# A change to a kernel

A Trainium2 kernel in raw Bass. Each change is traced through the code before it is run; then its result is given, and at the end why.

## The inputs

The reference program's inputs, by name, type and shape:

~~~text
L0_attn_x: float32 [4, 512, 256]
L0_attn_pre_norm_w: float32 [256]
L0_attn_w_a: float32 [256, 256]
L0_attn_w_i: float32 [256, 256]
L0_attn_w_v: float32 [256, 256]
L0_attn_out_proj_w: float32 [256, 256]
L0_attn_decay_bias: float32 [256]
L0_attn_ffn_norm_w: float32 [256]
L0_attn_w_gate_up: float32 [256, 2048]
L0_attn_w_down: float32 [1024, 256]
L0_ffn_w_router: float32 [256, 8]
L0_ffn_w_fc: float32 [8, 256, 256]
L0_ffn_w_proj: float32 [8, 256, 256]
~~~

## The kernel

This version passes the check below. Parts that the changes do not touch are left out, as marked.

~~~python
import concourse.bass as bass
from concourse import mybir
from contextlib import ExitStack
ALU = mybir.AluOpType
ACT = mybir.ActivationFunctionType
F32 = mybir.dt.float32
F32R = mybir.dt.float32r
F16 = mybir.dt.float16
BF16 = mybir.dt.bfloat16
I32 = mybir.dt.int32
U32 = mybir.dt.uint32
AX = mybir.AxisListType
P = 128
# ... lines 14 to 17 left out
GAIN_MIN = 1e-4
LOW = -3.0e38
KB = 1024
class Chain:
    def __init__(self, eng, sem):
        self.eng, self.sem, self.n = eng, sem, 0
    def step(self, ins):
        ins.then_inc(self.sem, 1)
        self.n += 1
        self.eng.wait_ge(self.sem, self.n)
def recurrent_moe_block(nc, x, pre_norm_w, w_a, w_i, w_v, out_proj_w, decay_bias, ffn_norm_w,
                        w_gate_up, w_down, w_router, w_fc, w_proj, out):
    B, S, D = x.shape
    E = w_router.shape[1]
    FF = w_down.shape[0]
    K = D // P
    J = S // P
    T = B * J
# ... lines 36 to 41 left out
    NB = (TOP * T * P - E) // P + E
# ... lines 43 to 49 left out
    with ExitStack() as ctx:
        def sem(name):
            return ctx.enter_context(nc.semaphore(name))
# ... lines 53 to 56 left out
        def room(size):
            at = top[0]
# ... lines 59 to 62 left out
        def put(name, shape, dt=F32, at=None):
            size = SIZE[dt]
            for n in shape[1:]:
                size *= n
            at = room(size) if at is None else at
            return nc.alloc_sbuf_tensor_at(name, shape, dt, offset=ORIGIN + at)
        pre_w, ffn_w, bias = put("pre_w", [P, K]), put("ffn_w", [P, K]), put("bias", [P, K])
        ident, ones = put("ident", [P, P]), put("ones", [P, P])
        before, ones_bf = put("before", [P, P], BF16), put("ones_bf", [P, P], BF16)
# ... lines 72 to 80 left out
        stats, mv = put("stats", [P, T, 6]), put("mv", [P, T, 2])
        tv, rn1, nb1, negm = put("tv", [P, T]), put("rn1", [P, T]), put("nb1", [P, T]), put("negm", [P, T])
# ... lines 83 to 96 left out
        Wpj_hi_at, Wpj_lo_at = room(16 * KB), room(16 * KB)
        Wpj = halves("Wpj", [P, E, K, D], Wpj_hi_at, Wpj_lo_at)
        Waiv_at = Wpj_lo_at
        Waiv = halves("Waiv", [P, K, 3 * D], Waiv_at, Waiv_at + 6 * KB)
        Wo = put("Wo", [P, K, D])
        hT = [(put(f"hT{u}_hi", [P, K, S], F32R, at), put(f"hT{u}_lo", [P, K, S], F32R, at + 4 * KB))
              for u, at in enumerate((Wpj_hi_at, Wpj_hi_at + 8 * KB))]
        slot_at = [room(8 * KB) for _ in range(3)]
        dec = [put(f"dec{b}", [P, K, S], F32, slot_at[b % 3]) for b in range(B)]
        gi = [put(f"gi{b}", [P, K, S], F32, slot_at[b % 3] + 4 * KB) for b in range(B)]
        cum_at = room(4 * KB)
        cum = put("cum", [P, K, S], F32, cum_at)
        X = [put(f"X{b}", [P, J, D]) for b in range(B)]
        h2T_at = [room(8 * KB), slot_at[1]]
        h2T = [(put(f"h2T{u}_hi", [P, K, S], F32R, at), put(f"h2T{u}_lo", [P, K, S], F32R, at + 4 * KB))
# ... lines 112 to 119 stand in the diff
        moe_at = room(20 * KB - 256)
        at_lane = put("at_lane", [P, TOP * T, P], F16, moe_at)
        zero = put("zero", [P, ROW], F32, moe_at)
        id_block = put("id_block", [P, TOP * T, NB + 1], F16, moe_at + 8 * KB)
        h2_first = put("h2_first", [P, J, D], F32, moe_at + 8 * KB + 2560)
        junk_first = put("junk_first", [P, J, D], BF16, moe_at + 8 * KB + 2560)
        over = [moe_at + 12 * KB + 2560]
        def small(name, shape, dt=F32):
# ... lines 128 to 130 left out
            at = over[0]
            over[0] = (at + size + 31) // 32 * 32
            return put(name, shape, dt, at)
# ... lines 134 to 146 left out
        assert over[0] <= moe_at + 20 * KB - 256
        over = [Wpj_lo_at + 12 * KB]
        at_block = small("at_block", [P, TOP * T, NB + 1], F16)
        past, expert_f = small("past", [P, NB + 1, E]), small("expert_f", [P, NB + 1])
        assert over[0] <= Wpj_lo_at + 16 * KB
# ... lines 152 to 156 left out
        yb = [small(f"yb{u}", [P, D]) for u in range(YB)]
        assert over[0] <= moe_at + 20 * KB - 256
        h2 = [h2_first] + [put("h2", [P, J, D], F32, cum_at)] * (B - 1)
        junk = [junk_first] + [put("junk", [P, J, D], BF16, cum_at)] * (B - 1)
        ps = ctx.enter_context(nc.psum_tensor("ps", [P, 8, 512], F32))
# ... lines 162 to 168 stand in the diff
        xT_done, hT_hi, hT_split, xhT_copied = sem("xT_done"), sem("hT_hi"), sem("hT_split"), sem("xhT_copied")
        logit_done, logit_copied = sem("logit_done"), sem("logit_copied")
        q2_ready, q_ready = sem("q2_ready"), sem("q_ready")
        zero_row, zero_stored = sem("zero_row"), sem("zero_stored")
        x_copied = sem("x_copied")
        aiv_done, a_ready, ig_ready, iv_ready = sem("aiv_done"), sem("a_ready"), sem("ig_ready"), sem("iv_ready")
        square_ready, sqrt_ready, signal_ready, rec_ready = (sem("square_ready"), sem("sqrt_ready"),
                                                             sem("signal_ready"), sem("rec_ready"))
        o_done, x1_done, ssq_ready, rn2_ready = sem("o_done"), sem("x1_done"), sem("ssq_ready"), sem("rn2_ready")
        h2_ready, h2T_done, h2T_hi, h2T_split = sem("h2_ready"), sem("h2T_done"), sem("h2T_hi"), sem("h2T_split")
        gap_ready, prob_ready, w_tok_ready, w_tok_stored = (sem("gap_ready"), sem("prob_ready"), sem("w_tok_ready"),
                                                            sem("w_tok_stored"))
        both_ready, count_done, count_taken = sem("both_ready"), sem("count_done"), sem("count_taken")
        block_ready, lane_ready = sem("block_ready"), sem("lane_ready")
        slots_done, routed, experts_ready = sem("slots_done"), sem("routed"), sem("experts_ready")
        g_done, u_done, sg_ready, gu_ready = sem("g_done"), sem("u_done"), sem("sg_ready"), sem("gu_ready")
        gu_hi, gu_split, down_done, down_added = sem("gu_hi"), sem("gu_split"), sem("down_done"), sem("down_added")
        gu_split_pool = sem("gu_split_pool")
        acc_added = [sem(f"acc_added{b}") for b in range(B)]
        xg_loaded = [sem(f"xg_loaded{u}") for u in range(XG)]
        t1_done, xg_hi, xg_split = sem("t1_done"), sem("xg_hi"), sem("xg_split")
        fc_done, relu_done, act_ready = sem("fc_done"), sem("relu_done"), sem("act_ready")
        t2_done, a_hi, a_split = sem("t2_done"), sem("a_hi"), sem("a_split")
        pj_done, p_ready, y_ready = sem("pj_done"), sem("p_ready"), sem("y_ready")
        y_added = [sem(f"y_added{u}") for u in range(2)]
        out_ready, out_stored = sem("out_ready"), sem("out_stored")
        def rows(w):
            return w.rearrange("(k p) n -> p k n", p=P)
        pieces = []
# ... lines 198 to 205 left out
        FFN_FIRST, FFN_ALL = 6, len(pieces)
# ... lines 207 to 210 left out
        ALL = len(pieces)
        UNDER_SCAN, UNDER_ROUTING = ALL - 4, ALL - 1
        w_loaded = [sem(f"w_loaded{n}") for n in range(ALL)]
        TX, LOGIT = 0, 7
        T1, T2, FC, PJ = 2, 3, 6, 7
        DOWN = 4
# ... lines 217 to 220 left out
        FIRST = 4
# ... lines 222 to 233 left out
        def gu_bank(d):
            if d < FIRST:
                return 2 * ((d + 1) % 2)
            return 0 if d <= LAST else 2 * ((d - LAST) % 2)
# ... lines 238 to 288 left out
        def _(pe):
# ... lines 290 to 294 left out
            def transpose_tokens(src, bank, done):
                for k in range(K):
                    for j in range(J):
                        last = nc.tensor.transpose(ps[:, bank + k, j * P:(j + 1) * P],
# ... lines 299 to 305 left out
            def logits(c):
                pe.wait_ge(xhT_copied, c + 1)
                if c == 0:
                    pe.wait_ge(router_loaded, 16)
                for j in range(J):
                    t = J * c + j
                    for k in range(K):
                        last = nc.tensor.matmul(ps[:, LOGIT, t * E:(t + 1) * E], xhT[c % 2][:, k, j * P:(j + 1) * P],
                                                Wr[:, k, :], start=k == 0, stop=k == K - 1)
                last.then_inc(logit_done, 1)
            def aiv(b, n):
                what, r = n // 2, n % 2
                if n == 0:
                    pe.wait_ge(hT_split, K * (b + 1))
                    if b == 0:
                        pe.wait_ge(w_lo, 3)
                p = 6 * b + n - 5
                if p >= 0:
                    pe.wait_ge(*rec_taken(p // 6, p % 6))
                if (b, n) == (B - 1, 1):
                    pe.wait_ge(count_taken, 1)
                col = what * D + r * P
                for m, (l, h) in enumerate(PRODUCTS):
                    for k in range(K):
                        last = product(ps[:, rec_bank(b, n), :], Waiv[l][:, k, col:col + P], hT[b % 2][h][:, k, :],
                                       m + k == 0, m == 2 and k == K - 1)
                last.then_inc(aiv_done, 1)
            def output_projection(b, side):
# ... lines 334 to 340 left out
                for j in (2 * side, 2 * side + 1):
                    for k in range(K):
                        last = nc.tensor.matmul(ps[:, side, (j % 2) * D:(j % 2 + 1) * D],
                                                dec[b][:, k, j * P:(j + 1) * P], Wo[:, k, :], start=k == 0, stop=k == K - 1)
                last.then_inc(o_done, 1)
            def transpose_h2(b, k):
                if k == 0:
                    pe.wait_ge(h2_ready, b + 1)
                    if b == 0:
                        pe.wait_ge(x1_done, J)
                    else:
                        pe.wait_ge(*[(gu_ready, d + 1) for d in TURN if TURN[d] == b][0])
                for j in range(J):
                    last = nc.tensor.transpose(ps[:, k, j * P:(j + 1) * P], h2[b][:, j, k * P:(k + 1) * P], ident[:, :])
                last.then_inc(h2T_done, 1)
            def count():
# ... lines 357 to 360 left out
                nc.tensor.matmul(ps[:, 7, 0:E * T], ones_bf[:, :], bothv, start=True, stop=True).then_inc(count_done, 1)
            def slots():
                pe.wait_ge(a_ready, K * B)
                for k in range(TOP):
                    pe.wait_ge(block_ready, k + 1)
                    pe.wait_ge(lane_ready, 2 * k + 2)
                    for n in range(k * T, (k + 1) * T):
                        last = nc.tensor.matmul(ps[:, 6, 0:NB + 1], at_lane[:, n, :], id_block[:, n, :],
                                                start=n == 0, stop=n == TOP * T - 1)
                last.then_inc(slots_done, 1)
            def gate_up(d, side, part=None):
                b, m = divmod(d, M)
                if side == 0 and part in (None, 0):
                    if m == 0:
                        pe.wait_ge(h2T_split, K * (b + 1))
                    if b == 0 and m in (0, 4):
                        pe.wait_ge(w_lo, FFN_FIRST if m == 0 else FFN_ALL)
                    if d == 0:
                        pe.wait_ge(ig_ready, K * B)
                    if d - 1 in PROJECT:
                        pe.wait_ge(x1_done, J * (PROJECT[d - 1] + 1))
# ... lines 382 to 389 left out
                lo, hi = (0, len(steps)) if part is None else (3 * part, 3 * part + 3)
                for n in range(lo, hi):
                    l, h, k = steps[n]
                    last = product(ps[:, gu_bank(d) + side, :], Wgu[l][:, k, col:col + P], h2T[b % 2][h][:, k, :],
                                   n == 0, n == len(steps) - 1, part is not None)
                if hi == len(steps):
                    last.then_inc(g_done if side == 0 else u_done, 1)
            def down(d, js=range(J)):
                b, m = divmod(d, M)
                if js[0] == 0:
# ... lines 400 to 402 left out
                    if m == 0 and b == 0:
                        pe.wait_ge(iv_ready, K * B)
                for j in js:
                    for n, (l, h) in enumerate(PRODUCTS):
                        last = product(ps[:, DOWN + j // 2, (j % 2) * D:(j % 2 + 1) * D],
                                       guT[d % 2][l][:, j * P:(j + 1) * P], Wd[h][:, m, :],
                                       m == 0 and j % 2 == 0 and n == 0, m == M - 1 and n == 2, True)
                if js[-1] == J - 1:
                    last.then_inc(down_done, 1)
# ... lines 412 to 415 left out
            for n in range(4):
                aiv(0, n)
            transpose_x(1)
            aiv(0, 4)
            aiv(0, 5)
            logits(0)
# ... lines 422 to 453 stand in the diff
            expert = {}
            def load_experts(i):
                n = min(XG, NB - i)
                regs = sets[i // XG % 2][:n]
                pe.reg_load(regs, expert_u[0:1, i:i + n])
                for v, reg in enumerate(regs):
                    expert[i + v] = pe.snap(reg, min_val=0, max_val=E - 1)
            def block_transpose(bank, src, done):
                for k in range(K):
                    last = nc.tensor.transpose(ps[:, bank, k * P:(k + 1) * P], src[:, k * P:(k + 1) * P], ident[:, :])
                last.then_inc(done, 1)
            def layer(bank, lhs, w, v, done):
                for n, (l, h) in enumerate(PRODUCTS):
                    for k in range(K):
                        last = product(ps[:, bank, 0:D], lhs[l][:, k, :], w[h][:, v, k, :],
                                       n + k == 0, n == 2 and k == K - 1)
                last.then_inc(done, 1)
            def expert_in(i):
                if i < NB:
                    pe.wait_ge(xg_loaded[i % XG], 16 * (i // XG + 1))
                    if i:
                        pe.wait_ge(xg_split, i)
                    else:
                        pe.wait_ge(gu_ready, FIRST - 1)
# ... lines 478 to 484 stand in the diff
                    else:
                        pe.wait_ge(count_taken, 1)
                    layer(PJ, aT[i % 2], Wpj, expert[i - 2], pj_done)
            def expert_out(i):
                if 0 <= i - 1 < NB:
                    pe.wait_ge(act_ready, i)
                    if i - 1:
                        pe.wait_ge(a_split, i - 1)
                    block_transpose(T2, act_e[(i - 1) % 2], t2_done)
                if i < NB:
                    pe.wait_ge(xg_split, i + 1)
                    if i:
# ... lines 497 to 503 stand in the diff
                    mine = blocks_of(d)
                    for v, i in enumerate(mine):
                        if i % XG == 0:
                            load_experts(i)
# ... lines 508 to 543 left out
        def _(act):
            A = nc.scalar
            def weights_hi(n):
                if n == UNDER_SCAN:
                    act.wait_ge(aiv_done, 6 * B)
                act.wait_ge(w_loaded[n], 16)
                A.activation(pieces[n][1][0], pieces[n][1][2], ACT.Copy).then_inc(w_hi, 1)
            def normalise_x(c):
                act.wait_ge(rstd_ready, c + 1)
                for j in range(J):
                    t = J * c + j
                    last = A.activation(X[c][:, j, :], X[c][:, j, :], ACT.Identity, scale=rn1[:, t:t + 1],
                                        bias=nb1[:, t:t + 1])
                last.then_inc(xh_ready, 1)
            def store_xh(c):
                act.wait_ge(xh_ready, c + 1)
                act.dma_start(xh_t[c], X[c][:, :, :]).then_inc(xh_stored[c], 16)
            def split_h(c):
                act.wait_ge(xT_done, c + 1)
                if c == 0:
                    act.wait_ge(small_loaded, 48)
                if c >= 2:
                    act.wait_ge(aiv_done, 6 * (c - 1))
                for k in range(K):
                    A.activation(hT[c % 2][0][:, k, :], ps[:, TX + k, :], ACT.Copy,
                                 scale=pre_w[:, k:k + 1]).then_inc(hT_hi, 1)
            def copy_xh(c):
                act.wait_ge(hT_split, K * (c + 1))
                if c >= 2:
                    act.wait_ge(logit_done, c - 1)
                A.activation(xhT[c % 2][:, :, :], ps[:, TX:TX + 2, :], ACT.Copy).then_inc(xhT_copied, 1)
            def decay(b, r):
                act.wait_ge(aiv_done, 6 * b + r + 1)
                if b == 3:
                    act.wait_ge(o_done, 2)
                A.activation(dec[b][:, r, :], ps[:, rec_bank(b, r), :], ACT.Sigmoid, bias=bias[:, r:r + 1]).then_inc(a_ready, 1)
                act.wait_ge(a_ready, K * b + r + 1)
# ... lines 581 to 595 stand in the diff
                    act.wait_ge(x1_done, J * b + j + 1)
                    last = A.activation(junk[b][:, j, :], X[b][:, j, :], ACT.Square, accum_out=ssq[:, J * b + j:J * b + j + 1])
                last.then_inc(ssq_ready, 1)
            def normalise(b):
                act.wait_ge(rn2_ready, b + 1)
                for j in range(J):
                    last = A.activation(h2[b][:, j, :], X[b][:, j, :], ACT.Copy, scale=rn2[:, J * b + j:J * b + j + 1])
                last.then_inc(h2_ready, 1)
            def split_h2(b):
                if b >= 2:
                    act.wait_ge(u_done, M * (b - 1))
                for k in range(K):
                    act.wait_ge(h2T_done, K * b + k + 1)
                    A.activation(h2T[b % 2][0][:, k, :], ps[:, k, :], ACT.Copy,
                                 scale=ffn_w[:, k:k + 1]).then_inc(h2T_hi, 1)
            def probabilities():
                act.wait_ge(gap_ready, 1)
                for k, sign in enumerate((1.0, -1.0)):
                    A.activation(prob[:, k, :], gap[:, :], ACT.Sigmoid, scale=sign).then_inc(prob_ready, 1)
            def gate(d):
                act.wait_ge(g_done, d + 1)
# ... lines 617 to 630 stand in the diff
                act.wait_ge(t1_done, i + 1)
                if i >= 2:
                    act.wait_ge(fc_done, i - 1)
                A.activation(xgT[i % 2][0][:, :, :].rearrange(flat), ps[:, T1, 0:D], ACT.Copy).then_inc(xg_hi, 1)
            def block_y(i):
# ... lines 636 to 639 left out
                A.activation(yb[i % YB][:, :], ps[:, PJ, 0:D], ACT.Copy,
                             scale=p_slot[:, i % 4:i % 4 + 1]).then_inc(y_ready, 1)
            def block_middle(i):
# ... lines 643 to 645 left out
                A.activation(aT[i % 2][0][:, :, :].rearrange(flat), ps[:, T2, 0:D], ACT.Copy).then_inc(a_hi, 1)
            def block_relu(i):
# ... lines 648 to 650 left out
                A.activation(act_e[i % 2][:, :], ps[:, FC, 0:D], ACT.Relu).then_inc(relu_done, 1)
# ... lines 652 to 655 left out
            for n in range(3):
                weights_hi(n)
            normalise_x(0)
            store_xh(0)
            normalise_x(1)
            split_h(0)
            copy_xh(0)
# ... lines 663 to 675 stand in the diff
            copy_xh(2)
            store_xh(3)
            input_gate(1, 0)
# ... lines 679 to 704 stand in the diff
                gate(d)
                split_gu(d)
                if d < 3:
                    weights_hi(UNDER_SCAN + d)
            weights_hi(ALL - 1)
            for d in range(FIRST, B * M):
                if d <= LAST:
                    for v, i in enumerate(blocks_of(d)):
                        block_in(i)
                        if v == 0 and d > FIRST:
# ... lines 715 to 717 left out
                        if v == 0:
                            gate(d)
# ... lines 720 to 734 left out
                if d in PROJECT or d in TURN:
# ... lines 736 to 740 left out
                    if d in TURN:
                        split_h2(TURN[d])
        @block.vector
        def _(dve):
            chain = Chain(dve, dve_chain)
            V = nc.vector
            def statistics(c):
                dve.wait_ge(x_loaded[c], 16)
                for t in range(J * c, J * (c + 1)):
                    last = V.bn_stats(stats[:, t, :], X[c][:, t % J, :])
                chain.step(last)
                for t in range(J * c, J * (c + 1)):
                    last = V.bn_aggr(mv[:, t, :], stats[:, t, :])
                chain.step(last)
# ... lines 755 to 760 stand in the diff
                    V.scalar_tensor_tensor(out=hT[c % 2][1][:, k, :], in0=ps[:, TX + k, :], scalar=pre_w[:, k:k + 1],
                                           in1=hT[c % 2][0][:, k, :].bitcast(F32), op0=ALU.mult,
                                           op1=ALU.subtract).then_inc(hT_split, 1)
            def scales():
                chain.step(V.tensor_scalar(q2[:, :], mv[:, :, 1], LN_EPS, None, ALU.add))
                chain.step(V.reciprocal(qt[:, :], q2[:, :]))
                chain.step(V.tensor_tensor(qt[:, :], qt[:, :], mv[:, :, 1], ALU.mult))
                V.tensor_scalar(q2[:, :], qt[:, :], RMS_EPS, None, ALU.add).then_inc(q2_ready, 1)
            def gated_value(b, r):
                dve.wait_ge(ig_ready, K * b + r + 1)
                dve.wait_ge(aiv_done, 6 * b + 5 + r)
                V.tensor_tensor(gi[b][:, r, :], gi[b][:, r, :], ps[:, rec_bank(b, 4 + r), :], ALU.mult).then_inc(iv_ready, 1)
# ... lines 773 to 779 stand in the diff
                dve.wait_ge(signal_ready, K * (2 if b == 1 else b) + r + 1)
                if b >= 2:
                    dve.wait_ge(h2T_done, K * b)
                chain.step(V.tensor_scalar(dec[b][:, r, :], dec[b][:, r, :], DECAY_MIN, None, ALU.max))
                chain.step(V.tensor_tensor_scan(cum[:, r, :], restart[:, :], dec[b][:, r, :], 0.0, ALU.max, ALU.mult))
            def recur(b, r):
                chain.step(V.scalar_tensor_tensor(out=gi[b][:, r, :], in0=cum[:, r, :], scalar=1.0, in1=gi[b][:, r, :],
                                                  op0=ALU.min, op1=ALU.mult))
                V.tensor_tensor_scan(dec[b][:, r, :], dec[b][:, r, :], gi[b][:, r, :], 0.0,
                                     ALU.mult, ALU.add).then_inc(rec_ready, 1)
            def add_residual(b, side):
# ... lines 791 to 793 left out
                for j in (2 * side, 2 * side + 1):
                    V.scalar_tensor_tensor(out=X[b][:, j, :], in0=X[b][:, j, :], scalar=q[:, J * b + j:J * b + j + 1],
                                           in1=ps[:, side, (j % 2) * D:(j % 2 + 1) * D],
                                           op0=ALU.mult, op1=ALU.add).then_inc(x1_done, 1)
            def split_h2(b):
                for k in range(K):
                    dve.wait_ge(h2T_hi, K * b + k + 1)
                    V.scalar_tensor_tensor(out=h2T[b % 2][1][:, k, :], in0=ps[:, k, :], scalar=ffn_w[:, k:k + 1],
                                           in1=h2T[b % 2][0][:, k, :].bitcast(F32), op0=ALU.mult,
                                           op1=ALU.subtract).then_inc(h2T_split, 1)
            def take_logits():
                dve.wait_ge(logit_done, B)
                ins = V.tensor_copy(logit[:, :, :], ps[:, LOGIT, 0:T * E].rearrange("p (t e) -> p t e", e=E))
                ins.then_inc(logit_copied, 1)
            def top_two():
                dve.wait_ge(logit_copied, 1)
                te = [P, T, E]
                rank_te = rank8[:, None, :].to_broadcast(te)
                work = logit
                for k in range(TOP):
                    chain.step(V.tensor_reduce(best[:, k, :], work[:, :, :], AX.X, ALU.max))
                    chain.step(V.tensor_tensor(tmp[:, :, :], work[:, :, :], best[:, k, :, None].to_broadcast(te),
                                               ALU.is_equal))
                    chain.step(V.tensor_tensor(tmp[:, :, :], tmp[:, :, :], rank_te, ALU.mult))
                    chain.step(V.tensor_reduce(first[:, k, :], tmp[:, :, :], AX.X, ALU.max))
                    chain.step(V.tensor_tensor(mask[:, k, :, :], rank_te, first[:, k, :, None].to_broadcast(te),
                                               ALU.is_equal))
                    if k == 0:
                        chain.step(V.scalar_tensor_tensor(out=lg2[:, :, :], in0=mask[:, 0, :, :], scalar=LOW,
                                                          in1=logit[:, :, :], op0=ALU.mult, op1=ALU.add))
                        work = lg2
                V.tensor_tensor(both[:, :, :].rearrange("p e t -> p t e"), mask[:, 0, :, :], mask[:, 1, :, :],
                                ALU.add).then_inc(both_ready, 1)
                dve.wait_ge(q_ready, 1)
                chain.step(V.tensor_tensor(gap[:, :], best[:, 0, :], best[:, 1, :], ALU.subtract))
                V.tensor_tensor(gap[:, :], gap[:, :], q[:, :], ALU.mult).then_inc(gap_ready, 1)
# ... lines 830 to 840 left out
            def place_tokens():
# ... lines 842 to 851 left out
                for k in range(TOP):
                    last = V.tensor_tensor(picked[:, k, :, :], mask[:, k, :, :],
# ... lines 854 to 862 left out
            def blocks(k):
                tb = [P, T, NB + 1]
                mine = slice(k * T, (k + 1) * T)
                chain.step(V.tensor_tensor(at_block[:, mine, :], lane16[:, None, 0:NB + 1].to_broadcast(tb),
                                           hi_f[:, mine, None].to_broadcast(tb), ALU.is_equal))
                V.tensor_tensor(id_block[:, mine, :], at_block[:, mine, :],
                                token[:, :, None].to_broadcast(tb), ALU.mult).then_inc(block_ready, 1)
            def lanes(part):
                if part == 0:
                    dve.wait_ge(zero_stored, 48)
                n = TOP * T // 4
                mine = slice(part * n, (part + 1) * n)
                V.tensor_tensor(at_lane[:, mine, :], lane16[:, None, :].to_broadcast([P, n, P]),
                                lo_f[:, mine, None].to_broadcast([P, n, P]), ALU.is_equal).then_inc(lane_ready, 1)
            def experts():
                be = [P, NB + 1, E]
                chain.step(V.tensor_tensor(past[:, :, :], blk_end[:, None, :].to_broadcast(be),
                                           lane[:, 0:NB + 1, None].to_broadcast(be), ALU.is_le))
                chain.step(V.tensor_reduce(expert_f[:, :], past[:, :, :], AX.X, ALU.add))
                V.tensor_scalar(expert_u[:, :], expert_f[:, :], float(E - 1), None, ALU.min)
                V.tensor_scalar(one_of[:, :, 0], past[:, :, 0], -1.0, 1.0, ALU.mult, ALU.add)
                V.tensor_tensor(one_of[:, :, 1:E], past[:, :, 0:E - 1], past[:, :, 1:E],
                                ALU.subtract).then_inc(experts_ready, 1)
            def token_weights():
                dve.wait_ge(prob_ready, TOP)
                for k in range(TOP):
                    last = V.tensor_tensor(prob[:, k, :], prob[:, k, :], q2[:, :], ALU.mult)
                chain.step(last)
                te = [P, T, E]
                V.tensor_tensor(tmp[:, :, :], mask[:, 0, :, :], prob[:, 0, :, None].to_broadcast(te), ALU.mult)
                chain.step(V.tensor_tensor(lg2[:, :, :], mask[:, 1, :, :], prob[:, 1, :, None].to_broadcast(te),
                                           ALU.mult))
                V.tensor_tensor(w_tok[:, :, :], tmp[:, :, :], lg2[:, :, :], ALU.add).then_inc(w_tok_ready, 1)
            def block_list():
                dve.wait_ge(slots_done, 1)
                chain.step(V.tensor_scalar(row_of[:, :], ps[:, 6, 0:NB + 1], 0.0, lane_p[:, 0:1], ALU.is_equal,
# ... lines 899 to 910 stand in the diff
            def split_gu(d):
                dve.wait_ge(gu_hi, d + 1)
                V.tensor_tensor(guT[d % 2][1][:, :], gu[d % 2][:, :], guT[d % 2][0][:, :].bitcast(F32),
                                ALU.subtract).then_inc(gu_split, 1)
            def take_down(b):
                dve.wait_ge(h2_ready, b + 1)
                dve.wait_ge(down_done, M * (b + 1))
                for side in range(2):
                    two = X[b][:, 2 * side:2 * side + 2, :].rearrange("p j d -> p (j d)")
                    last = V.tensor_tensor(two, two, ps[:, DOWN + side, :], ALU.add)
                last.then_inc(down_added, 1)
            def add_down(b):
                dve.wait_ge(acc_added[b], 32)
                dve.wait_ge(down_done, M * (b + 1))
                for side in range(2):
                    two = X[b][:, 2 * side:2 * side + 2, :].rearrange("p j d -> p (j d)")
                    V.tensor_tensor(two, two, ps[:, DOWN + side, :], ALU.add).then_inc(out_ready, 1)
            def block_weight(i):
# ... lines 929 to 933 left out
                V.scalar_tensor_tensor(out=picks[:, i % 2, :], in0=xg[i % XG][:, D:ROW], scalar=1.0,
                                       in1=one_of[:, i, :], op0=ALU.mult, op1=ALU.mult,
                                       accum_out=p_slot[:, i % 4:i % 4 + 1]).then_inc(p_ready, 1)
            flat = "p k n -> p (k n)"
            def block_in(i):
                dve.wait_ge(xg_hi, i + 1)
                V.tensor_tensor(xgT[i % 2][1][:, :, :].rearrange(flat), ps[:, T1, 0:D],
                                xgT[i % 2][0][:, :, :].rearrange(flat).bitcast(F32), ALU.subtract).then_inc(xg_split, 1)
            def block_square(i):
                dve.wait_ge(relu_done, i + 1)
                V.tensor_tensor(act_e[i % 2][:, :], ps[:, FC, 0:D], act_e[i % 2][:, :], ALU.mult).then_inc(act_ready, 1)
            def block_middle(i):
                dve.wait_ge(a_hi, i + 1)
                V.tensor_tensor(aT[i % 2][1][:, :, :].rearrange(flat), ps[:, T2, 0:D],
                                aT[i % 2][0][:, :, :].rearrange(flat).bitcast(F32), ALU.subtract).then_inc(a_split, 1)
            statistics(0)
# ... lines 950 to 1006 stand in the diff
                        block_in(i)
                        if v == 0 and d - 1 in PROJECT:
                            add_residual(PROJECT[d - 1], 1)
                        if v == 0 and d > FIRST:
                            split_gu(d - 1)
                        if v == 1:
                            up(d)
# ... lines 1014 to 1050 left out
        def _(pool):
# ... lines 1052 to 1070 left out
            def root_x(c):
# ... lines 1072 to 1074 left out
                G.tensor_tensor(nb1[:, mine], rn1[:, mine], negm[:, mine], ALU.mult).then_inc(rstd_ready, 1)
# ... lines 1076 to 1078 left out
            def root_h2(b):
                pool.wait_ge(ssq_ready, b + 1)
                mine = slice(J * b, J * (b + 1))
                chain.step(G.tensor_scalar(sn[:, mine], ssq[:, mine], 1.0 / D, RMS_EPS, ALU.mult, ALU.add))
                G.tensor_tensor(rn2[:, mine], sn[:, mine], minus_half[:, mine], ALU.pow).then_inc(rn2_ready, 1)
            def weights_lo(n):
                pool.wait_ge(w_hi, n + 1)
                hi, lo, raw = pieces[n][1]
                G.tensor_tensor(lo, raw, hi.bitcast(F32), ALU.subtract).then_inc(w_lo, 1)
            def split_gu(d):
                pool.wait_ge(gu_hi, d + 1)
                G.tensor_tensor(guT[d % 2][1][:, :], gu[d % 2][:, :], guT[d % 2][0][:, :].bitcast(F32),
                                ALU.subtract).then_inc(gu_split_pool, 1)
# ... lines 1092 to 1105 left out
            def add_sum(u, b):
                pool.dma_start(X[b][:, :, :], acc_t[u][b], accum_op=ALU.add).then_inc(acc_added[b], 16)
            root_x(0)
            for n in range(3):
                weights_lo(n)
# ... lines 1111 to 1125 stand in the diff
            pool.wait_ge(w_tok_stored, 16)
# ... lines 1127 to 1133 stand in the diff
                    if i + XG < NB:
                        gather(i + XG)
                    if i >= 3:
                        scatter(i - 3)
                    if v == 0 and d - 1 in PROJECT:
                        root_h2(PROJECT[d - 1])
# ... lines 1140 to 1149 left out
            pool.wait_ge(h2_ready, B)
# ... lines 1151 to 1179 left out
~~~

## The check

Each version is built for the chip and then run in the instruction-level simulator with its race detector on. The run must end, and the outputs must be finite and agree with the reference within bounds. A version can fail by a data race, a semaphore race, a deadlock, NaN or inf, wrong values, a read of memory that it has not written, or a refusal by the build. The simulator fills memory that was never written with NaN and refuses most reads of bytes that still belong to an earlier tile. The race detector takes semaphore waits and drains, with what follows from them, as order. Queue order serves between TensorE's matmuls and transposes, except in the row-tile case below; on another engine it does not order a compute instruction's write after an earlier compute instruction's read, whatever the distance. It also counts as data races, when nothing orders them, two engines on one PSUM bank and 32-partition quadrant, reads included; two matmuls from different row tiles of one tiling mode into one bank and quadrant; and two Pool instructions in which different Q7 cores both read or both write the same 16 partitions, the cores being counted from each operand's start partition. A wait on an engine's compute instruction covers its earlier compute instructions. Most reads of SBUF or PSUM bytes last written under another tensor's name are refused, padding included.

## Change 1, to the kernel above

~~~diff
--- before.py
+++ after.py
@@ -112,8 +112,8 @@
                for u, at in enumerate(h2T_at)]
         gu_at = room(4 * KB)
         gu = [put(f"gu{u}", [P, S], F32, gu_at + 2 * KB * u) for u in range(2)]
-        gain = [put(f"gain{u}", [P, K, S], F32, at) for u, at in enumerate((cum_at, gu_at))]
         guT_at = room(8 * KB)
+        gain = [put(f"gain{b}", [P, K, S], F32, at) for b, at in enumerate((cum_at, gu_at, cum_at, guT_at))]
         guT = [(put(f"guT{u}_hi", [P, S], F32R, guT_at + 4 * KB * u),
                 put(f"guT{u}_lo", [P, S], F32R, guT_at + 4 * KB * u + 2 * KB)) for u in range(2)]
         xhT = [put(f"xhT{u}", [P, K, S], F32, guT_at + 4 * KB * u) for u in range(2)]
@@ -162,7 +162,7 @@
         x_loaded = [sem(f"x_loaded{b}") for b in range(B)]
         small_loaded, router_loaded, wo_loaded = sem("small_loaded"), sem("router_loaded"), sem("wo_loaded")
         consts_ready = sem("consts_ready")
-        w_hi, w_lo = sem("w_hi"), sem("w_lo")
+        w_hi, w_lo, we_lo = sem("w_hi"), sem("w_lo"), sem("we_lo")
         dve_chain, pool_chain = sem("dve_chain"), sem("pool_chain")
         var_ready, rstd_ready, xh_ready = sem("var_ready"), sem("rstd_ready"), sem("xh_ready")
         xh_stored = [sem(f"xh_stored{b}") for b in range(B)]
@@ -422,32 +422,32 @@
             aiv(1, 0)
             aiv(1, 1)
             transpose_x(2)
-            for n in range(2, 6):
+            for n in range(2, 4):
                 aiv(1, n)
             logits(1)
+            for n in range(4, 6):
+                aiv(1, n)
             transpose_x(3)
+            logits(2)
             aiv(2, 0)
             aiv(2, 1)
-            logits(2)
-            aiv(2, 2)
-            aiv(2, 3)
             logits(3)
-            aiv(2, 4)
-            aiv(2, 5)
             output_projection(0, 0)
             output_projection(0, 1)
+            for n in range(2, 6):
+                aiv(2, n)
+            transpose_h2(0, 0)
+            transpose_h2(0, 1)
             aiv(3, 0)
             count()
             for n in range(1, 6):
                 aiv(3, n)
-            transpose_h2(0, 0)
-            transpose_h2(0, 1)
             for d in range(FIRST):
                 gate_up(d, 0)
                 gate_up(d, 1)
                 if d:
                     down(d - 1)
-                if d == 2:
+                if d == 0:
                     slots()
             pe.wait_ge(experts_ready, 1)
             sets = [[pe.alloc_register(f"expert{s}_{v}") for v in range(XG)] for s in range(2)]
@@ -478,7 +478,7 @@
                     block_transpose(T1, xg[i % XG], t1_done)
                 if 0 <= i - 2 < NB:
                     if i == 2:
-                        pe.wait_ge(w_lo, ALL)
+                        pe.wait_ge(we_lo, ALL - FFN_ALL)
                     pe.wait_ge(a_split, i - 1)
                     if i - 2:
                         pe.wait_ge(y_ready, i - 2)
@@ -497,7 +497,7 @@
                         pe.wait_ge(act_ready, i)
                     else:
                         pe.wait_ge(routed, 1)
-                        pe.wait_ge(w_lo, FFN_ALL + 4)
+                        pe.wait_ge(we_lo, 4)
                     layer(FC, xgT[i % 2], Wfc, expert[i], fc_done)
             for d in range(FIRST, B * M):
                 if d <= LAST:
@@ -581,15 +581,15 @@
                 if b == 2:
                     act.wait_ge(rec_ready, r + 1)
                 if b == 3:
-                    act.wait_ge(signal_ready, K + r + 1)
-                A.activation(gain[b % 2][:, r, :], dec[b][:, r, :], ACT.Square).then_inc(square_ready, 1)
+                    act.wait_ge(logit_done, 3)
+                A.activation(gain[b][:, r, :], dec[b][:, r, :], ACT.Square).then_inc(square_ready, 1)
             def input_gate(b, r):
                 act.wait_ge(aiv_done, 6 * b + 3 + r)
                 A.activation(gi[b][:, r, :], ps[:, rec_bank(b, 2 + r), :], ACT.Sigmoid).then_inc(ig_ready, 1)
             def gains(b):
                 for r in range(K):
                     act.wait_ge(square_ready, K * b + r + 1)
-                    A.activation(gain[b % 2][:, r, :], gain[b % 2][:, r, :], ACT.Sqrt, scale=-1.0,
+                    A.activation(gain[b][:, r, :], gain[b][:, r, :], ACT.Sqrt, scale=-1.0,
                                  bias=one[:, 0:1]).then_inc(sqrt_ready, 1)
             def squares(b):
                 for j in range(J):
@@ -617,14 +617,15 @@
                 if d >= 2:
                     act.wait_ge(*gu_is_split(d - 2))
                 else:
-                    act.wait_ge(signal_ready, K * 3 + d + 1)
-                A.activation(gu[d % 2][:, :], ps[:, gu_bank(d), :], ACT.Sigmoid if d < FIRST else ACT.Silu).then_inc(sg_ready, 1)
+                    act.wait_ge(signal_ready, K + d + 1)
+                A.activation(gu[d % 2][:, :], ps[:, gu_bank(d), :], ACT.Silu).then_inc(sg_ready, 1)
             def split_gu(d):
                 act.wait_ge(gu_ready, d + 1)
                 if d >= 2:
                     act.wait_ge(down_done, d - 1)
                 if d < 2:
                     act.wait_ge(logit_done, B)
+                    act.wait_ge(signal_ready, K * B)
                 A.activation(guT[d % 2][0][:, :], gu[d % 2][:, :], ACT.Copy).then_inc(gu_hi, 1)
             flat = "p k n -> p (k n)"
             def block_in(i):
@@ -663,13 +664,12 @@
             store_xh(1)
             decay(0, 0)
             decay(0, 1)
-            normalise_x(2)
-            split_h(1)
             input_gate(0, 0)
             input_gate(0, 1)
+            split_h(1)
+            gains(0)
             copy_xh(1)
             store_xh(2)
-            normalise_x(3)
             decay(1, 0)
             decay(1, 1)
             split_h(2)
@@ -679,26 +679,27 @@
             input_gate(1, 1)
             split_h(3)
             copy_xh(3)
-            gains(0)
-            gains(1)
-            for n in range(3, 6):
-                weights_hi(n)
+            weights_hi(3)
+            squares(0)
+            weights_hi(4)
+            weights_hi(5)
+            normalise(0)
             decay(2, 0)
             decay(2, 1)
             input_gate(2, 0)
             input_gate(2, 1)
-            for n in range(6, 9):
-                weights_hi(n)
-            squares(0)
-            normalise(0)
+            weights_hi(6)
+            split_h2(0)
             decay(3, 0)
             decay(3, 1)
             probabilities()
             input_gate(3, 0)
             input_gate(3, 1)
+            gains(1)
             gains(2)
+            weights_hi(7)
+            weights_hi(8)
             gains(3)
-            split_h2(0)
             for n in range(9, 13):
                 weights_hi(n)
             for d in range(FIRST):
@@ -755,6 +756,13 @@
                 V.tensor_scalar(negm[:, J * c:J * (c + 1)], mv[:, J * c:J * (c + 1), 0], -1.0, None, ALU.mult)
                 V.tensor_scalar(tv[:, J * c:J * (c + 1)], mv[:, J * c:J * (c + 1), 1], 1.0 + RMS_EPS,
                                 LN_EPS * RMS_EPS, ALU.mult, ALU.add).then_inc(var_ready, 1)
+            def normalise_x(c):
+                dve.wait_ge(rstd_ready, c + 1)
+                for j in range(J):
+                    t = J * c + j
+                    last = V.tensor_scalar(X[c][:, j, :], X[c][:, j, :], mv[:, t, 0:1], rn1[:, t:t + 1],
+                                           ALU.subtract, ALU.mult)
+                last.then_inc(xh_ready, 1)
             def split_h(c):
                 for k in range(K):
                     dve.wait_ge(hT_hi, K * c + k + 1)
@@ -773,7 +781,7 @@
             def signal(b, r):
                 dve.wait_ge(sqrt_ready, K * b + r + 1)
                 dve.wait_ge(iv_ready, K * b + r + 1)
-                V.scalar_tensor_tensor(out=gi[b][:, r, :], in0=gain[b % 2][:, r, :], scalar=GAIN_MIN, in1=gi[b][:, r, :],
+                V.scalar_tensor_tensor(out=gi[b][:, r, :], in0=gain[b][:, r, :], scalar=GAIN_MIN, in1=gi[b][:, r, :],
                                        op0=ALU.max, op1=ALU.mult).then_inc(signal_ready, 1)
             def cumulate(b, r):
                 dve.wait_ge(square_ready, K * b + r + 1)
@@ -899,12 +907,12 @@
                                            ALU.mult))
                 V.scalar_tensor_tensor(out=gather_u[:, :], in0=ps[:, 6, 0:NB + 1], scalar=float(N), in1=row_of[:, :],
                                        op0=ALU.add, op1=ALU.add).then_inc(routed, 1)
-            def gate(d):
+            def weights_lo(n):
+                dve.wait_ge(w_hi, n + 1)
+                hi, lo, raw = pieces[n][1]
+                V.tensor_tensor(lo, raw, hi.bitcast(F32), ALU.subtract).then_inc(we_lo, 1)
+            def up(d):
                 dve.wait_ge(sg_ready, d + 1)
-                chain.step(V.tensor_tensor(gu[d % 2][:, :], gu[d % 2][:, :], ps[:, gu_bank(d), :], ALU.mult))
-            def up(d):
-                if d >= FIRST:
-                    dve.wait_ge(sg_ready, d + 1)
                 dve.wait_ge(u_done, d + 1)
                 V.tensor_tensor(gu[d % 2][:, :], gu[d % 2][:, :], ps[:, gu_bank(d) + 1, :],
                                 ALU.mult).then_inc(gu_ready, 1)
@@ -950,57 +958,63 @@
             statistics(1)
             split_h(0)
             statistics(2)
+            normalise_x(2)
             dve.wait_ge(consts_ready, 1)
             V.tensor_copy(lane16[:, :], lane_i[:, :])
             V.tensor_copy(token[:, :], token_i[:, :])
             chain.step(V.tensor_copy(lane[:, :], lane_i[:, :]))
             V.tensor_scalar(lane_p[:, :], token[:, 0:1], float(N), None, ALU.add)
             chain.step(V.tensor_scalar(rank8[:, :], lane[:, 0:E], -1.0, float(E), ALU.mult, ALU.add))
+            statistics(3)
             split_h(1)
-            statistics(3)
-            scales()
             gated_value(0, 0)
             gated_value(0, 1)
-            split_h(2)
-            gated_value(1, 0)
-            gated_value(1, 1)
-            split_h(3)
+            normalise_x(3)
+            scales()
             signal(0, 0)
             signal(0, 1)
             cumulate(0, 0)
             recur(0, 0)
+            split_h(2)
             cumulate(0, 1)
             recur(0, 1)
-            take_logits()
-            signal(1, 0)
-            signal(1, 1)
-            top_two()
+            split_h(3)
+            gated_value(1, 0)
+            gated_value(1, 1)
             add_residual(0, 0)
             add_residual(0, 1)
+            take_logits()
+            top_two()
             gated_value(2, 0)
             gated_value(2, 1)
             take_counts()
             place_tokens()
-            token_weights()
+            split_h2(0)
             blocks(0)
+            blocks(1)
             gated_value(3, 0)
             gated_value(3, 1)
-            blocks(1)
-            split_h2(0)
+            token_weights()
+            lanes(0)
+            lanes(1)
+            lanes(2)
+            lanes(3)
+            experts()
+            signal(1, 0)
+            signal(1, 1)
             signal(2, 0)
             signal(2, 1)
             signal(3, 0)
             signal(3, 1)
             for d in range(FIRST):
-                gate(d)
                 up(d)
-                if d < 2:
-                    lanes(2 * d)
-                    lanes(2 * d + 1)
-                if d == 1:
-                    experts()
-                if d == 2:
+                if d == 0:
                     block_list()
+                if d < 3:
+                    weights_lo(FFN_ALL + 2 * d)
+                    weights_lo(FFN_ALL + 2 * d + 1)
+            weights_lo(ALL - 2)
+            weights_lo(ALL - 1)
             for d in range(FIRST, B * M):
                 if d <= LAST:
                     for v, i in enumerate(blocks_of(d)):
@@ -1111,15 +1125,11 @@
             for c in range(1, B):
                 root_x(c)
             root_q()
+            root_h2(0)
             for n in range(3, 9):
-                weights_lo(n)
-            root_h2(0)
-            for n in range(9, 13):
                 weights_lo(n)
             for d in range(FIRST):
                 split_gu(d)
-                if d < 3:
-                    weights_lo(UNDER_SCAN + d)
             pool.wait_ge(routed, 1)
             for c in range(B):
                 pool.wait_ge(xh_stored[c], 16)
@@ -1127,7 +1137,6 @@
             pool.wait_ge(zero_stored, 48)
             for i in range(XG):
                 gather(i)
-            weights_lo(ALL - 1)
             pool.wait_ge(x_copied, 16)
             for d in range(FIRST, LAST + 1):
                 for v, i in enumerate(blocks_of(d)):
~~~

### Trace

1. The diff, in order.
- `gain` becomes four buffers: 0 and 2 at `cum_at`, 1 at `gu_at`, 3 at `guT_at`.
- New semaphore `we_lo`.
- PE: the `aiv`, `logits`, `output_projection` and `transpose_h2` calls are reordered, and `slots()` moves to d == 0. Expert layers wait on `we_lo`.
- ACT: `decay(3)` waits on `logit_done` 3. `gains` indexes by b. `gate` waits on `signal_ready` K+d+1 and always uses Silu. `split_gu` for d < 2 also waits on `signal_ready` K*B. The main order changes.
- DVE: gains `normalise_x` and `weights_lo`, loses `gate`, and is reordered.
- Pool: `root_h2(0)` comes first, and `weights_lo` is left with n = 0..8.

2. Sizes. `gain` is [128, 2, 512] F32, so 4 KiB. `gu` is 2 × 2 KiB and `guT` is 8 KiB. No room is added.

3. `gain[3]` lies on `xhT[0]` and on `guT[0]`'s two halves. Can the square overwrite `xhT[0]` while PE reads it? The users of `xhT[0]` are c = 0 and 2. `act.wait_ge(logit_done, 3)` covers `logits(2)`, and `logits(3)` uses `xhT[1]`, 4 KiB higher. At the far end, `signal(3,1)` is increment 8 of `signal_ready`, and `split_gu` for d < 2 waits for `K * B` = 8. Pool's lower half waits on `gu_hi`, so it follows. Ordered at both ends.

4. `gain[1]` lies on `gu0` and `gu1`. DVE issues the signals as 0, 1, 2, 3, so `signal(1,0)` is count 3 and `signal(1,1)` count 4. `gate(0)` waits for 3 and `gate(1)` for 4, each protecting its own 2 KiB half.

5. `gain[0]`, `cum` and `gain[2]` share bytes. `cumulate(0,r)` waits for `signal_ready` r+1, so `gain[0]` has been read. `decay(2,r)` waits for `rec_ready` r+1, after `recur(0,r)` read `cum[:, r]`. `cumulate(1,r)` waits for K*2+r+1, which is `signal(2,r)`, the last reader of `gain[2]`. Each read finds bytes last written under its own name.

6. `xh_ready` is now raised by two engines. Could DVE's `normalise_x(2)` land before ACT's `normalise_x(1)` and satisfy a wait for 2? DVE runs `split_h(0)` first, which waits on `hT_hi` 1 and 2. ACT raises those in its own `split_h(0)`, issued after `normalise_x(1)`. A wait on an ACT compute instruction covers the earlier compute ones, so counts 1 and 2 have landed before DVE adds 3. `normalise_x(3)` follows on DVE. The semaphore is ordered.

7. Operands of the new `normalise_x`. It writes X in place after `bn_stats` read it. The path `var_ready`, Pool, `rstd_ready`, DVE wait orders this. `mv` and `rn1` are both F32 [P,1] scalars; the Trainium skill requires two pointer scalars to share a dtype, and they do. `rn1` is covered because `rstd_ready` sits on the later `nb1` instruction.

8. Deadlock in the first half. `normalise_x(2)` needs only `root_x(2)`, whose Pool predecessors need `weights_hi(0..2)` and `statistics(2)`. `normalise_x(3)` needs `root_x(3)`, and `statistics(3)` is already issued.
 PE `aiv(1,3)` has p = 4 and needs `gated_value(0,0)`, before which DVE has only `split_h(1)`. `aiv(1,4)` has p = 5, also met. ACT `split_h(3)` needs `aiv_done` 12, and PE issues `aiv(1,5)` before `transpose_x(3)`. `logits(3)` needs `copy_xh(3)`, which needs DVE `split_h(3)`; that sits ahead of `gated_value(1,0)` and `add_residual`. No cycle.

9. Middle part. `output_projection(0)` feeds `add_residual(0)`, then ACT `squares(0)`, Pool `root_h2(0)`, ACT `normalise(0)`, and PE `transpose_h2(0)`. Does PE block on work that ACT does only after `normalise(0)`? `aiv(2,2..5)` has p = 9..12; p = 12 is `decay(2,0)`, next on ACT after `normalise(0)`, and `normalise(0)` does not need `aiv(2,5)`. `decay(2,0)` needs `aiv_done` 13 and `rec_ready` 1, both earlier. DVE waits in `take_counts` for `count`, which PE issues after `aiv(3,0)` (p = 13, `decay(2,1)`). That chain does not need DVE's later `split_h2(0)`. Its ACT half waits only on `h2T_done`.

10. PSUM. `p = 6 * b + n - 5` gives five rotating banks. `gate_up(0)` in banks 2 and 3 waits for `ig_ready` 8; `slots` in bank 6 waits for `a_ready` 8; `down` waits for `iv_ready` 8. These fit a rotation over banks 2 to 6 with indices 19 to 23 last. `transpose_h2(0)` in banks 0 and 1 waits for `x1_done` 4, so `add_residual` has finished reading. `gate_up(1)` in those banks follows `h2T_split`.

11. `slots()` at d == 0 needs `block_ready` 2 and `lane_ready` 4. DVE issues both block calls and all four lane calls before `up(0)`, which needs only `gate_up(0)`, issued before `slots`. `block_list` follows `up(0)`. `lanes(0)` keeps its `zero_stored` wait. The zero store's own lines are left out.

12. `weights_lo` on DVE. The last Wpj lower piece reaches `at_block` and `past` at `Wpj_lo_at + 12 * KB`. Does anything order DVE's write after DVE's own reads of these? Queue order would not. `block_list` runs between, and its `chain.step` waits cover all earlier DVE instructions. The earlier Wpj pieces over Waiv depend on `w_hi`, behind ACT's `aiv_done` 6*B.

13. Counts. Pool raises `w_lo` 3 + 6 = 9 times. The old sequence 9..12, ALL-4..ALL-1 gives ALL = 17, with FFN_ALL = 9. DVE does 9..14, then 15 and 16: 8 = ALL - FFN_ALL. Pieces 13 and 14 need ACT's `split_gu(0)` and `split_gu(1)`, which need `up(0)` and `up(1)`; DVE has issued these. Piece 15 needs ACT past `split_gu(2)`, with `up(2)` issued; piece 16 needs `split_gu(3)`, whose `down_done` 2 is `down(1)` at d == 2. No cycle. Any wait on `w_lo` above 9 in the unseen loader would hang; those lines are left out.

14. Removed `gate` on DVE. Silu on ACT gives g·sigmoid(g), the same product, as later d use. `up` waits for both `sg_ready` and `u_done`. `token_weights` moves after the blocks; its `tmp` write stands behind a chain step.

15. Every printed reuse closes. The riskiest new accesses are `gain[3]` over `xhT[0]`, closed by `logit_done` 3, and the shared `xh_ready`, closed by `split_h(0)` on DVE. The forecast is a pass, with residual doubt over the unseen loader.

Verdict before the run: it passes the check (chance of passing: 75 in 100).

### Result

The version passed the check.

## Why change 1 passed

A near version read memory that it had not written, or went out of bounds:

~~~text
RuntimeError: Attempt to read data for sbuf tensor gain1_128 (id: 86) accessed memory that's potentially conflicting with
  - xhT1_136 (line 68, 
~~~

From that version to this one:

~~~diff
--- before.py
+++ after.py
@@ -114,5 +114,5 @@
         gu = [put(f"gu{u}", [P, S], F32, gu_at + 2 * KB * u) for u in range(2)]
         guT_at = room(8 * KB)
-        gain = [put(f"gain{b}", [P, K, S], F32, at) for b, at in enumerate((cum_at, guT_at + 4 * KB, cum_at, gu_at))]
+        gain = [put(f"gain{b}", [P, K, S], F32, at) for b, at in enumerate((cum_at, gu_at, cum_at, guT_at))]
         guT = [(put(f"guT{u}_hi", [P, S], F32R, guT_at + 4 * KB * u),
                 put(f"guT{u}_lo", [P, S], F32R, guT_at + 4 * KB * u + 2 * KB)) for u in range(2)]
@@ -581,6 +581,6 @@
                 if b == 2:
                     act.wait_ge(rec_ready, r + 1)
-                if b == 1:
-                    act.wait_ge(logit_done, 2)
+                if b == 3:
+                    act.wait_ge(logit_done, 3)
                 A.activation(gain[b][:, r, :], dec[b][:, r, :], ACT.Square).then_inc(square_ready, 1)
             def input_gate(b, r):
@@ -618,5 +618,5 @@
                     act.wait_ge(*gu_is_split(d - 2))
                 else:
-                    act.wait_ge(signal_ready, K * 3 + d + 1)
+                    act.wait_ge(signal_ready, K + d + 1)
                 A.activation(gu[d % 2][:, :], ps[:, gu_bank(d), :], ACT.Silu).then_inc(sg_ready, 1)
             def split_gu(d):
@@ -626,4 +626,5 @@
                 if d < 2:
                     act.wait_ge(logit_done, B)
+                    act.wait_ge(signal_ready, K * B)
                 A.activation(guT[d % 2][0][:, :], gu[d % 2][:, :], ACT.Copy).then_inc(gu_hi, 1)
             flat = "p k n -> p (k n)"
~~~

The weakest place is the reuse of `guT_at` and `gu_at` by the squares. `gain[1]` is written in `decay(1, r)`, but its first reader, `gains(1)`, comes much later on ACT, after `copy_xh(3)`.

In the near version `gain1` stood at `guT_at + 4 * KB`, the bytes of `xhT1`. Its `logit_done` 2 wait protected only the older use, `logits(1)`. `copy_xh(3)` then wrote `xhT[3 % 2]` over the squares before the Sqrt read them. The message names that pair: a read of `gain1` on bytes of `xhT1`. The reading instruction is not printed; it is likely the Sqrt in `gains(1)`.

The passing version puts `gain[1]` at `gu_at`, which no `xhT` touches. The next writer there is `gate(d)`, held by `signal_ready, K + d + 1`: 3 and 4, the counts of `signal(1,0)` and `signal(1,1)`.

`gain[3]` takes `guT_at`, the bytes of `xhT0`. Its last writer, `copy_xh(2)`, precedes `decay(3, r)` on ACT. Its last reader, `logits(2)`, is covered by `logit_done` 3. `act.wait_ge(signal_ready, K * B)`, that is 8, keeps `guT` off until `signal(3,1)` has read.

The rule comes from the stated check: most reads of bytes last written under another tensor's name are refused.

On a chip. No chip run of this version is shown, and a pass in the simulator leaves that open.

The trace in hindsight. The forecast was right. Steps 3 and 4 decided it, with the counts 3, 4 and 8 correct; step 4 did not consider `xhT1`, the neighbour that broke the near version.

Step 8 is false in "before which DVE has only `split_h(1)`": `normalise_x(2)`, the `consts_ready` wait and `statistics(3)` also stand ahead of `gated_value(0,0)`. None of these makes a cycle.

Step 1 is false in "`root_h2(0)` comes first": it follows `weights_lo(0..2)`, the `root_x` calls and `root_q()`, and precedes `weights_lo(3)`.

Step 11 is false in "which needs only `gate_up(0)`": `up(0)` also waits for `sg_ready` 1, from ACT's `gate(0)`, which itself waits for `signal_ready` 3. DVE has issued `signal(1,0)` before `up(0)`, so this makes no cycle.

Steps 8 to 10 rest on the left-out `rec_taken` and `rec_bank`, step 9 also on `count`, and step 12 on the left-out list of pieces. The pass settles the doubt over the loader's `w_lo` waits in the simulator.

To carry over. When a buffer is moved onto bytes shared with a double-buffered tensor, list every later write of that slot up to the moved buffer's last read, not only the earlier reads that its first write must await.
